# A change to a kernel

A Trainium2 kernel in raw Bass. Each change is traced through the code before it is run; then its result is given, and at the end why.

## The kernel

This version passes the check below. Parts that the changes do not touch are left out, as marked.

~~~python
from contextlib import ExitStack
import concourse.bass as bass
from concourse import mybir
F32 = mybir.dt.float32
F32R = mybir.dt.float32r
I32 = mybir.dt.int32
U32 = mybir.dt.uint32
ALU = mybir.AluOpType
ACT = mybir.ActivationFunctionType
P = 128
QUADS = 4
QS = P // QUADS
HALF = 2 * P
BANK = 512
BANKS = 5
SELECTED = 10
SPAN = 8
RING = 5
TILE_SLOTS = 2
ID_SLOTS = 10
STAGE_OF = [0, 1, 2, 1, 2, 0, 1, 0, 1, 0]
def table_chunks(rows):
    chunks = -(-rows // P)
    while rows % chunks:
        chunks += 1
    return rows // chunks, chunks
def dlrm_tower(nc, bottom, ids, sel_ids, gather_tables, select_tables, w_top1, b_top1, w_top2, b_top2, w_top3, out):
    B, D = bottom.shape
    NGA, NSEL = len(gather_tables), len(select_tables)
    NF = NGA + NSEL
    HALVES = B // HALF
    TILES = 2 * HALVES
    PAIRS = NF * (NF - 1) // 2
    H1, H2 = w_top1.shape[1], w_top2.shape[1]
    M1, M2 = H1 // P, H2 // P
    QN = HALF // QUADS
    assert D == P and w_top1.shape[0] == D + PAIRS + D and NF < QS and M1 == 4 and M2 == 2
    NG = NF - 1
    PAIR_ROWS = [min(P, PAIRS - a) for a in range(0, PAIRS, P)]
    CH = len(PAIR_ROWS)
    X_ORDER = [CH] + list(reversed(range(CH)))
    ONES = -(-PAIR_ROWS[-1] // QS) * QS
    X_ROWS = PAIR_ROWS[:-1] + [ONES + 1, D]
    PACKS = []
# ... lines 45 to 51 left out
    PACKS_OF = [len([pack for pack in PACKS if pack[3] == c]) for c in range(CH)]
    POOL_PACKS = PACKS[5::6]
    SP_PACKS, ACT_PACKS = [[pack for pack in PACKS if pack not in POOL_PACKS][n::2] for n in range(2)]
    POOL_PACKS_OF = [len([pack for pack in POOL_PACKS if pack[3] == c]) for c in range(CH)]
    assert CH == 3
    NGR = -(-NGA // 4)
    GROUPS = [list(range(g * NGA // NGR, (g + 1) * NGA // NGR)) for g in range(NGR)]
    shapes = sorted({t.shape[0] for t in select_tables})
    FOURS = []
    for rows in shapes:
        of_shape = [i for i in range(NSEL) if select_tables[i].shape[0] == rows]
        FOURS += [(of_shape[a:a + 4],) + table_chunks(rows) for a in range(0, len(of_shape), 4)]
    K = FOURS[0][1]
    assert all(k == K for _, k, _ in FOURS) and all(four[-1] - four[0] == len(four) - 1 for four, _, _ in FOURS)
    CHUNKS = [table_chunks(t.shape[0])[1] for t in select_tables]
    CHUNK_AT = [sum(CHUNKS[:i]) for i in range(NSEL)]
    TWOS = [(four[a:a + 2], k, chunks) for four, k, chunks in FOURS for a in range(0, len(four), 2)]
    TWOS = TWOS[:1] + TWOS[-1:] + TWOS[1:-2] + [([i], k, chunks) for four, k, chunks in TWOS[-2:-1] for i in four]
    TABLE_ORDER = [i for two, _, _ in TWOS for i in two]
    PIECES = [(n, a, min(BANK // D, CHUNKS[i] - a)) for n, i in enumerate(TABLE_ORDER) for a in range(0, CHUNKS[i], BANK // D)]
    SPLIT_BY = [len([1 for x, _, _ in PIECES if x <= n]) for n in range(NSEL)]
    PIECES_OF = [[p for p, (n, _, _) in enumerate(PIECES) if TABLE_ORDER[n] in two] for two, _, _ in TWOS]
    SETS = [TWOS] + [FOURS] * (HALVES - 1)
    ONEHOTS = [[(j, c) for j, (_, _, chunks) in enumerate(sets) for c in range(chunks)] for sets in SETS]
    OH_AT = [sum(len(one) for one in ONEHOTS[:h]) for h in range(HALVES + 1)]
    ROW_IDS = sorted({c for _, _, c in FOURS})
    ROW_AT = {c: sum(x for x in ROW_IDS if x < c) for c in ROW_IDS}
    GRAMS = P // QUADS // SPAN
    TWO = QUADS // 2
    SIDE = P // 2
    ROWS = SIDE + TWO * NF
    COLS = TWO * NG
    def rows_behind(h, j):
        if h:
            return range(NGR) if j == max(0, len(FOURS) - 2) else range(0)
        return range(j - 1, NGR if j == len(TWOS) - 1 else j) if 0 < j <= NGR else range(0)
    def bottom_behind(h):
        return max(0, len(FOURS) - 2) if h else len(TWOS) - 1
    assert len(TWOS) - 1 <= NGR
    SET_START = [four[0] for four, _, _ in TWOS]
    use, fill, used, upto = {}, {}, [0] * BANKS, {}
    def take(*key):
        n = use["next"] = use.get("next", -1) + 1
        use[key] = (n % BANKS, used[n % BANKS])
        used[n % BANKS] += 1
        if key[0] != "select":
            fill[key] = len(fill) + 1
    def take_mlp(h, *layers):
        for layer in layers:
            for m in range({"mlp1": 2, "mlp2": M2, "mlp3": 1}[layer]):
                take(layer, h, m)
# ... lines 103 to 128 left out
    grams = nc.dram_tensor("grams", [TILES, QUADS, NF, NG, QS], F32, kind="Internal").ap()
    with ExitStack() as ctx:
        def sb(name, shape, dt=F32):
            return ctx.enter_context(nc.sbuf_tensor(name, shape, dt))
        def sem(name):
            return ctx.enter_context(nc.semaphore(name))
        ident = sb("ident", [P, P])
# ... lines 136 to 139 left out
        tab_hi = sb("tab_hi", [P, sum(CHUNKS), D], F32R)
        tab_lo = sb("tab_lo", [P, sum(CHUNKS), D], F32R)
        emb = sb("emb", [P, TILE_SLOTS, NGA, D])
        embT = sb("embT", [P, 2, P, NF])
        inter = sb("inter", [P, COLS, QS])
        misc = sb("misc", [P, (CH + 1) * HALF])
        x_hi = sb("x_hi", [P, M1 + 2, HALF], F32R)
        x_lo = sb("x_lo", [P, M1 + 2, HALF], F32R)
        w1_hi = sb("w1_hi", [P, CH + 1, H1], F32R)
        w1_lo = sb("w1_lo", [P, CH + 1, H1], F32R)
        w2_hi = sb("w2_hi", [P, M1, H2], F32R)
        w2_lo = sb("w2_lo", [P, M1, H2], F32R)
        small = sb("small", [P, 2 * M2])
        w3, b2 = small[:, 0:M2], small[:, M2:2 * M2]
        h2 = sb("h2", [P, M2, HALF])
        y = row_id[:, 0:TILES].bitcast(F32)
        y_rows = misc[0:TILES, CH * HALF:CH * HALF + P]
        packed = misc[:, 0:CH * HALF].rearrange("p (c n) -> p c n", c=CH)
        bot = misc[:, CH * HALF:(CH + 1) * HALF].rearrange("p (b d) -> p b d", d=D)
        PAIRS_AT, ODD_AT, H1_AT = 2, M1 + 1, [3, 4, 1, 2]
        stage = [misc, inter[:, :, :].rearrange("p c n -> p (c n)"), emb[:, 1, :, :].rearrange("p f d -> p (f d)")]
        assert max(CHUNKS) * D <= min(COLS * QS, NGA * D) and D * (HALF // P) == HALF and CH == 3 and len(TABLE_ORDER) == len(STAGE_OF)
        assert all(CHUNKS[i] * D <= (CH + 1) * HALF for n, i in enumerate(TABLE_ORDER) if STAGE_OF[n] == 0)
        wide = [packed[:, 0:2, :].rearrange("p c n -> p (c n)"), h2[:, :, :].rearrange("p m n -> p (m n)")]
        W1_ORDER = [2, 0, 1]
        W1_WIDE = [0, 1, 1]
        w2_raw = [wide[1 - half].rearrange("p (c n) -> p c n", n=H2) for half in range(2)]
        ident_hi = tab_lo[0:K, CHUNK_AT[TABLE_ORDER[-1]] + CHUNKS[TABLE_ORDER[-1]] - 1, 0:K]
        assert K <= D
        work = ctx.enter_context(nc.psum_tensor("work", [P, BANKS, BANK], F32))
        row_idf = ctx.enter_context(nc.psum_tensor("row_idf", [P, sum(ROW_IDS)], F32))
        gram = ctx.enter_context(nc.psum_tensor("gram", [P, 2, SPAN, SIDE], F32))
        hi_banks = gram[:, :, :, :].rearrange("p n q c -> p n (q c)")
# ... lines 173 to 176 left out
        row_idf_ready = sem("row_idf_ready")
        ident_zeroed = sem("ident_zeroed")
        ident_ready = sem("ident_ready")
        gram_zeroed = sem("gram_zeroed")
        table_staged = [sem(f"table_staged_{i}") for i in range(1 + max(STAGE_OF))]
        table_hi = sem("table_hi")
        table_lo = sem("table_lo")
        ident_hi_ready = sem("ident_hi_ready")
        hi_copied = sem("hi_copied")
        w1_bot_loaded = sem("w1_bot_loaded")
        w1_loaded = [sem(f"w1_loaded_{c}") for c in range(CH)]
        w2_loaded = [sem(f"w2_loaded_{half}") for half in range(2)]
        w1_bot_summed = sem("w1_bot_summed")
        w1_hi_ready = sem("w1_hi_ready")
        w1_split = sem("w1_split")
        w1_padded = sem("w1_padded")
        ones_zeroed = sem("ones_zeroed")
        ones_ready = sem("ones_ready")
        w2_hi_ready = sem("w2_hi_ready")
        w2_split = sem("w2_split")
# ... lines 197 to 214 left out
        def bank(*key):
            return work[:, use[key][0], :]
        def is_filled(eng, *key):
            eng.wait_ge(filled, fill[key])
        def is_freed(eng, *key):
            eng.wait_ge(freed[use[key][0]], use[key][1] + 1)
        def freeing(*key):
            return freed[use[key][0]]
        def by_tile(*key):
            return bank(*key)[:, 0:HALF].rearrange("d (s t b) -> d t s b", s=QUADS, t=2)
        def load_packs(eng, t, packs, loaded):
            for f, g, n, c, k in packs:
                eng.dma_start(packed[k:k + n, c, t % 2 * P:(t % 2 + 1) * P].rearrange("k (s n) -> k s n", s=QUADS),
                              grams[t, :, f, g:g + n, :].rearrange("s k n -> k s n")).then_inc(loaded[c], 16)
        def load_packs_of_half(eng, h):
            both = grams[2 * h:2 * h + 2].rearrange("t s f g n -> (t s) f g n")
            for f, g, n, c, k in PACKS:
                eng.dma_start(packed[k:k + n, c, :].rearrange("k (s n) -> k s n", s=2 * QUADS),
                              both[:, f, g:g + n, :].rearrange("s k n -> k s n")).then_inc(packs_loaded[c], 16)
        @block.sync
        def _(sp):
            sp.dma_start(ids_all[:, 0:2, :], ids_v[:, 0:2, :]).then_inc(ids_loaded[0], 16)
            for n, i in enumerate(TABLE_ORDER):
                ahead = [x for x in range(n) if STAGE_OF[x] == STAGE_OF[n]]
                if ahead:
                    sp.wait_ge(table_lo, SPLIT_BY[ahead[-1]])
                k, chunks = table_chunks(select_tables[i].shape[0])
                for part in (slice(0, k // 16 * 16), slice(k // 16 * 16, k)):
                    sp.dma_start(stage[STAGE_OF[n]][part, 0:chunks * D],
                                 select_tables[i].rearrange("(p c) d -> p (c d)", c=chunks)[part, :]).then_inc(table_staged[STAGE_OF[n]], 16)
                if i in SET_START:
                    j = SET_START.index(i)
                    two = slice(i, i + len(TWOS[j][0]))
                    sp.dma_start(ids_bc[:, two, :], sel_ids[0][:, two, :].to_broadcast([P, len(TWOS[j][0]), HALF])).then_inc(ids_bc_first[j], 16)
                if n == 3:
                    sp.dma_start(ids_all[:, 2:, :], ids_v[:, 2:ID_SLOTS, :]).then_inc(ids_loaded[1], 16)
            sp.wait_ge(table_lo, len(PIECES))
            sp.dma_start(bot[:, :, :], bottom_v[0]).then_inc(bot_loaded, 16)
            sp.wait_ge(w1_padded, 1)
            sp.dma_start(wide[W1_WIDE[2]][ONES:ONES + 1, :], b_top1.rearrange("(o n) -> o n", o=1)).then_inc(w1_loaded[2], 16)
            for n, c in enumerate(W1_ORDER):
                if n:
                    sp.wait_ge(w1_split, n)
                sp.dma_start(wide[W1_WIDE[c]][0:PAIR_ROWS[c], :], w_top1[D + c * P:D + c * P + PAIR_ROWS[c], :]).then_inc(w1_loaded[c], 16)
            def load_w2(half):
                sp.wait_ge(w1_split, CH + 1 - half)
                sp.dma_start(w2_raw[half], w_top2.rearrange("(c p) n -> p c n", p=P)[:, half * 2:half * 2 + 2, :]).then_inc(w2_loaded[half], 16)
            load_w2(1)
            def store(t):
                sp.wait_ge(extracted, (t + 1) * GRAMS)
                for q in range(QUADS):
                    row, col = q // TWO * SIDE + q % TWO * NF, q % TWO * NG
                    sp.dma_start(grams[t, q, 1:NF, :, :], inter[row + 1:row + NF, col:col + NG, :]).then_inc(stored, 16)
                sp.wait_ge(stored, 16 * QUADS * (t + 1))
            for h in range(HALVES):
                if h + 1 < HALVES:
                    sp.wait_ge(onehot_ready, OH_AT[h + 1])
                    sp.dma_start(ids_bc[:, :, :], sel_ids[h + 1].to_broadcast([P, NSEL, HALF])).then_inc(ids_bc_loaded, 16)
                store(2 * h)
                if h == 0:
                    load_w2(0)
                if h + 1 == HALVES:
                    sp.wait_ge(packed_split, CH * h)
                    load_packs(sp, 2 * h, PACKS, packs_loaded)
# ... lines 279 to 287 left out
                else:
                    if h:
                        sp.wait_ge(packed_split, CH * h)
                    else:
                        sp.wait_ge(w2_split, 1)
                    load_packs_of_half(sp, h)
            is_freed(sp, "y", 0)
            sp.dma_start(out_v[0], y_rows[0:HALVES, :].rearrange("m (s b) -> m s b", s=QUADS)).then_inc(y_stored, 16)
            sp.wait_ge(y_stored, 32)
        @block.gpsimd
        def _(pool):
            for c in ROW_IDS:
                pool.iota(row_id[:, ROW_AT[c]:ROW_AT[c] + c], pattern=[[1, c]], base=0, channel_multiplier=c).then_inc(row_id_ready, 1)
            pool.wait_ge(ident_zeroed, 1)
            pool.affine_select(out=ident[:, :], in_=ident[:, :], compare_op=ALU.not_equal, fill=1.0,
                               base=0, pattern=[[-1, P]], channel_multiplier=1).then_inc(ident_ready, 1)
            pool.wait_ge(ids_loaded[0], 16)
            for t in range(TILES):
                if t == 1:
                    pool.wait_ge(table_lo, SPLIT_BY[max(n for n, to in enumerate(STAGE_OF) if to == 2)])
                if t == 2:
                    pool.wait_ge(ids_loaded[1], 16)
                if t == ID_SLOTS:
                    pool.wait_ge(ids_loaded[2], 16)
                for g, features in enumerate(GROUPS):
                    if t >= TILE_SLOTS:
                        is_filled(pool, "rows", t - TILE_SLOTS, g)
                    for f in features:
                        pool.indirect_dma_start(
                            out=emb[:, t % TILE_SLOTS, f, :], out_offset=None, in_=gather_tables[f],
                            in_offset=bass.IndirectOffsetOnAxis(ap=ids_all[:, t % ID_SLOTS, f:f + 1].bitcast(U32), axis=0),
                        ).then_inc(gathered[t % TILE_SLOTS][g], 16)
            pool.wait_ge(packed_split, CH * (HALVES - 1))
            pool.wait_ge(stored, 16 * QUADS * TILES)
            load_packs(pool, TILES - 1, POOL_PACKS, packs_pool)
        @block.tensor
        def _(pe):
            def take_bank(*key):
                b, n = use[key]
                if n:
                    pe.wait_ge(freed[b], n)
                return work[:, b, :]
            def copy_hi(pieces):
                for p in pieces:
                    n, a, count = PIECES[p]
                    at = CHUNK_AT[TABLE_ORDER[n]] + a
                    pe.wait_ge(table_hi, n + 1)
                    if p >= 2:
                        pe.wait_ge(table_lo, p - 1)
                    nc.tensor.matmul(hi_banks[0:K, p % 2, 0:count * D], ident_hi, tab_hi[0:K, at:at + count, :].rearrange("p c d -> p (c d)"),
                                     start=True, stop=True).then_inc(hi_copied, 1)
            def select(h, j):
                four, k, chunks = SETS[h][j]
                banks = [take_bank("select", h, j, b) for b in range(-(-len(four) // 2))]
                for c in range(chunks):
                    if h == 0 and c == chunks - 2 and j + 1 < len(TWOS):
                        copy_hi(PIECES_OF[j + 1][:2])
                    at = OH_AT[h] + ONEHOTS[h].index((j, c))
                    pe.wait_ge(onehot_ready, at + 1)
                    for i, f in enumerate(four):
                        if h == 0 and c == 0:
                            pe.wait_ge(table_lo, SPLIT_BY[TABLE_ORDER.index(f)])
                        out = banks[i // 2][:, i % 2 * HALF:(i % 2 + 1) * HALF]
                        for part in (tab_hi, tab_lo):
                            mm = nc.tensor.matmul(out, part[0:k, CHUNK_AT[f] + c, :], onehot[0:k, at % RING, i * HALF:(i + 1) * HALF],
                                                  start=(c == 0 and i % 2 == 0 and part is tab_hi),
                                                  stop=(c == chunks - 1 and part is tab_lo), skip_group_check=True)
                    mm.then_inc(onehot_used, 1)
            def rows(t, groups):
                for g in groups:
                    features = GROUPS[g]
                    pe.wait_ge(gathered[t % TILE_SLOTS][g], (t // TILE_SLOTS + 1) * 16 * len(features))
                    out = take_bank("rows", t, g)
                    for j, f in enumerate(features):
                        last = nc.tensor.transpose(out[:, j * P:(j + 1) * P], emb[:, t % TILE_SLOTS, f, :], ident[:, :])
                    last.then_inc(filled, 1)
            def products(t, us):
                for b, n in enumerate(upto["gram", t]):
                    pe.wait_ge(freed[b], n)
                for u in us:
                    n = t * GRAMS + u
                    if n == 0:
                        pe.wait_ge(gram_zeroed, 1)
                    if n >= 2:
                        pe.wait_ge(extracted, n - 1)
                    for q in range(SPAN):
                        a = (u * SPAN + q) * QUADS
# ... lines 375 to 379 left out
            def bottom_rows(h):
                pe.wait_ge(bot_loaded, (h + 1) * 16)
                out = take_bank("bottom", h)
                for b in range(HALF // P):
                    last = nc.tensor.transpose(out[:, b * P:(b + 1) * P], bot[:, b, :], ident[:, :])
                last.then_inc(filled, 1)
            def mlp1(h):
# ... lines 387 to 389 left out
                for n, c in enumerate(X_ORDER):
# ... lines 391 to 393 left out
                    else:
                        pe.wait_ge(packed_split, h * CH + n)
                    for m, out in enumerate(blocks):
                        cols = slice(m * P, (m + 1) * P)
# ... lines 398 to 402 left out
            def mlp2(h):
                if h == 0:
                    pe.wait_ge(weights_loaded, 16 * 2)
                    pe.wait_ge(w2_split, 2)
                for m in range(M2):
                    out = take_bank("mlp2", h, m)[:, 0:HALF]
                    for c in range(M1):
                        if m == 0:
                            is_freed(pe, "mlp1", h, c // 2)
                        cols, at = slice(m * P, (m + 1) * P), H1_AT[c]
                        nc.tensor.matmul(out, w2_hi[:, c, cols], x_hi[:, at, :], start=(c == 0), stop=False)
                        nc.tensor.matmul(out, w2_hi[:, c, cols], x_lo[:, at, :], start=False, stop=False)
                        last = nc.tensor.matmul(out, w2_lo[:, c, cols], x_hi[:, at, :], start=False, stop=(c == M1 - 1))
                    last.then_inc(filled, 1)
            def mlp3(h):
                out = take_bank("mlp3", h, 0)
                for c in range(M2):
                    is_freed(pe, "mlp2", h, c)
                    for t in range(HALF // P):
                        last = nc.tensor.matmul(out[:, t:t + 1], h2[:, c, t * P:(t + 1) * P], w3[:, c:c + 1],
                                                start=(c == 0 and t == 0), stop=(c == M2 - 1), skip_group_check=True)
                last.then_inc(filled, 1)
            pe.wait_ge(ident_ready, 1)
            pe.wait_ge(ident_hi_ready, 1)
            copy_hi(PIECES_OF[0])
            for h in range(HALVES):
                for j in range(len(SETS[h])):
                    select(h, j)
                    if h == 0 and j + 1 < len(TWOS):
                        copy_hi(PIECES_OF[j + 1][2:])
                    rows(2 * h, rows_behind(h, j))
                    if j == bottom_behind(h):
                        bottom_rows(h)
# ... lines 436 to 453 left out
            is_freed(pe, "mlp3", HALVES - 1, 0)
            nc.tensor.transpose(out[0:TILES, 0:P], y, ident[:, :]).then_inc(filled, 1)
        def rows_out(eng, copy, t, g):
            f, k = GROUPS[g][0], len(GROUPS[g])
            is_filled(eng, "rows", t, g)
            copy(embT[:, t % 2, :, f:f + k],
                 bank("rows", t, g)[:, 0:k * P].rearrange("d (f n) -> d n f", n=P)).then_inc(freeing("rows", t, g), 1)
        @block.vector
        def _(dve):
            dve.memset(ident[:, :], 0.0).then_inc(ident_zeroed, 1)
            dve.wait_ge(row_id_ready, len(ROW_IDS))
            nc.vector.tensor_copy(row_idf[:, :], row_id[:, :]).then_inc(row_idf_ready, 1)
            dve.wait_ge(row_idf_ready, 1)
            def split_piece(p):
                n, a, count = PIECES[p]
                i = TABLE_ORDER[n]
                rows = slice(CHUNK_AT[i] + a, CHUNK_AT[i] + a + count)
                dve.wait_ge(hi_copied, p + 1)
                nc.vector.tensor_tensor(tab_lo[0:K, rows, :].rearrange("p c d -> p (c d)"), stage[STAGE_OF[n]][0:K, a * D:(a + count) * D],
                                        hi_banks[0:K, p % 2, 0:count * D], ALU.subtract).then_inc(table_lo, 1)
            def one_hot(h, n):
                j, c = ONEHOTS[h][n]
                four, k, chunks = SETS[h][j]
                at = OH_AT[h] + n
                if h == 0 and c == 0:
                    dve.wait_ge(ids_bc_first[j], 16)
                elif n == 0:
                    dve.wait_ge(ids_bc_loaded, 16 * h)
                if at >= RING:
                    dve.wait_ge(onehot_used, at - RING + 1)
                width = len(four) * HALF
                nc.vector.tensor_tensor(onehot[0:k, at % RING, 0:width],
                                        ids_bc[0:k, four[0]:four[-1] + 1, :].rearrange("p i n -> p (i n)"),
                                        row_idf[0:k, ROW_AT[chunks] + c:ROW_AT[chunks] + c + 1].to_broadcast([k, width]), ALU.is_equal).then_inc(onehot_ready, 1)
            def split_w1_bottom():
                dve.wait_ge(w1_bot_loaded, 32)
                nc.vector.tensor_tensor(wide[0], wide[0], wide[1], ALU.add).then_inc(w1_bot_summed, 1)
                dve.wait_ge(w1_bot_summed, 1)
                dve.memset(packed[ONES - QS:ONES, CH - 1, :], 0.0).then_inc(ones_zeroed, 1)
                dve.memset(packed[ONES:ONES + 1, CH - 1, :], 1.0).then_inc(ones_ready, 1)
                dve.memset(wide[1][ONES - QS:ONES + 1, :], 0.0).then_inc(w1_padded, 1)
                nc.vector.tensor_copy(w1_hi[:, CH, :], wide[0]).then_inc(w1_hi_ready, 1)
                dve.wait_ge(w1_hi_ready, 1)
                nc.vector.tensor_tensor(w1_lo[:, CH, :], wide[0], w1_hi[:, CH, :].bitcast(F32), ALU.subtract).then_inc(w1_split, 1)
            def split_w1(c):
                k, raw = X_ROWS[c], wide[W1_WIDE[c]]
                dve.wait_ge(w1_loaded[c], 32 if c == 2 else 16)
                nc.vector.tensor_copy(w1_hi[0:k, c, :], raw[0:k, :]).then_inc(w1_hi_ready, 1)
                dve.wait_ge(w1_hi_ready, W1_ORDER.index(c) + 2)
                nc.vector.tensor_tensor(w1_lo[0:k, c, :], raw[0:k, :], w1_hi[0:k, c, :].bitcast(F32), ALU.subtract).then_inc(w1_split, 1)
            def split_w2(half):
                cs = slice(2 * half, 2 * half + 2)
                dve.wait_ge(w2_loaded[half], 16)
                nc.vector.tensor_copy(w2_hi[:, cs, :], w2_raw[half]).then_inc(w2_hi_ready, 1)
                dve.wait_ge(w2_hi_ready, 2 - half)
                nc.vector.tensor_tensor(w2_lo[:, cs, :], w2_raw[half], w2_hi[:, cs, :].bitcast(F32), ALU.subtract).then_inc(w2_split, 1)
            def split_h1(h):
                for b in range(M1 // 2):
                    at = H1_AT[2 * b]
                    dve.wait_ge(h1_hi_ready, h * (M1 // 2) + b + 1)
                    nc.vector.scalar_tensor_tensor(out=x_lo[:, at:at + 2, :].rearrange("p m n -> p (m n)"), in0=bank("mlp1", h, b), scalar=0.0,
                                                   in1=x_hi[:, at:at + 2, :].bitcast(F32).rearrange("p m n -> p (m n)"),
                                                   op0=ALU.max, op1=ALU.subtract).then_inc(freeing("mlp1", h, b), 1)
            def split_packed(h):
                for n, c in enumerate(X_ORDER[1:]):
                    k = X_ROWS[c]
                    dve.wait_ge(packed_hi_ready, h * CH + n + 1)
                    nc.vector.tensor_tensor(x_lo[0:k, PAIRS_AT + c, :], packed[0:k, c, :], x_hi[0:k, PAIRS_AT + c, :].bitcast(F32), ALU.subtract).then_inc(packed_split, 1)
            def split_bottom(h):
                at = h % 2 * ODD_AT
                dve.wait_ge(bottom_hi_ready, h + 1)
                nc.vector.tensor_tensor(x_lo[:, at, :].rearrange("d (t s b) -> d t s b", t=2, s=QUADS), by_tile("bottom", h),
                                        x_hi[:, at, :].bitcast(F32).rearrange("d (t s b) -> d t s b", t=2, s=QUADS), ALU.subtract).then_inc(freeing("bottom", h), 1)
            dve.wait_ge(ident_ready, 1)
            nc.vector.tensor_copy(ident_hi, ident[0:K, 0:K]).then_inc(ident_hi_ready, 1)
            for h in range(HALVES):
                for n, (j, c) in enumerate(ONEHOTS[h]):
                    if h == 0 and c == 0:
                        for p in PIECES_OF[j]:
                            split_piece(p)
                    if h == 1 and n == RING:
                        split_w2(0)
                    if h > 1 and n == RING:
                        split_h1(h - 2)
                    one_hot(h, n)
                if h == 0:
                    dve.memset(gram[P // QUADS:SIDE, :, :, :], 0.0).then_inc(gram_zeroed, 1)
                    split_w1_bottom()
                split_bottom(h)
                if h:
                    split_packed(h - 1)
                if h == 0:
                    for c in W1_ORDER[:2]:
                        split_w1(c)
                if h == HALVES - 1:
                    split_h1(h - 1)
                for g in range(1, NGR, 2):
                    rows_out(dve, nc.vector.tensor_copy, 2 * h + 1, g)
                if h == 0:
                    split_w1(W1_ORDER[2])
                    split_w2(1)
            split_packed(HALVES - 1)
            split_h1(HALVES - 1)
        @block.scalar
        def _(act):
            def round_tables(j):
                for i in TWOS[j][0]:
                    n, rows = TABLE_ORDER.index(i), slice(CHUNK_AT[i], CHUNK_AT[i] + CHUNKS[i])
                    act.wait_ge(table_staged[STAGE_OF[n]], 32 * STAGE_OF[:n + 1].count(STAGE_OF[n]))
                    nc.scalar.copy(tab_hi[0:K, rows, :].rearrange("p c d -> p (c d)"), stage[STAGE_OF[n]][0:K, 0:CHUNKS[i] * D]).then_inc(table_hi, 1)
            def load_weights():
                act.wait_ge(table_lo, len(PIECES))
                act.dma_start(wide[0], w_top1[0:D, :]).then_inc(w1_bot_loaded, 16)
                act.dma_start(wide[1], w_top1[D + PAIRS:, :]).then_inc(w1_bot_loaded, 16)
                with nc.allow_non_contiguous_dma(reason="a few hundred elements"):
                    act.dma_start(w3[:, :], w_top3.rearrange("(c p) one -> p (c one)", p=P)).then_inc(weights_loaded, 16)
                    act.dma_start(b2[:, :], b_top2.rearrange("(c p) -> p c", p=P)).then_inc(weights_loaded, 16)
            def select_out(h, j):
                four, k, chunks = SETS[h][j]
                act.wait_ge(onehot_used, OH_AT[h] + max(x for x, one in enumerate(ONEHOTS[h]) if one[0] == j) + 1)
                for b in range(-(-len(four) // 2)):
                    two = four[2 * b:2 * b + 2]
                    f, n = NGA + two[0], len(two)
                    nc.scalar.copy(embT[:, :, :, f:f + n], bank("select", h, j, b)[:, 0:n * HALF].rearrange("d (f i p) -> d i p f", f=n, p=P)
                                   ).then_inc(freeing("select", h, j, b), 1)
            def extract(t, u):
                n = t * GRAMS + u
                act.wait_ge(grammed, n + 1)
                if t:
                    act.wait_ge(stored, 16 * QUADS * t)
                nc.scalar.copy(inter[0:ROWS, :, u * SPAN:(u + 1) * SPAN],
                               gram[0:ROWS, n % 2, :, 0:COLS].rearrange("f q g -> f g q")).then_inc(extracted, 1)
            def round_packed(h):
                if h:
                    is_filled(act, "mlp2", h - 1, M2 - 1)
                else:
                    act.wait_ge(ones_zeroed, 1)
                    act.wait_ge(ones_ready, 1)
                for c in X_ORDER[1:]:
                    k = X_ROWS[c]
                    if h + 1 < HALVES:
                        act.wait_ge(packs_loaded[c], 16 * PACKS_OF[c] * (h + 1))
                    else:
                        act.wait_ge(packs_loaded[c], 16 * (PACKS_OF[c] * (h + 2) - POOL_PACKS_OF[c]))
                        act.wait_ge(packs_pool[c], 16 * POOL_PACKS_OF[c])
                    nc.scalar.copy(x_hi[0:k, PAIRS_AT + c, :], packed[0:k, c, :]).then_inc(packed_hi_ready, 1)
            def round_bottom(h):
                is_filled(act, "bottom", h)
                if h > 1:
                    is_filled(act, "mlp1", h - 2, 1)
                nc.scalar.copy(x_hi[:, h % 2 * ODD_AT, :].rearrange("d (t s b) -> d t s b", t=2, s=QUADS), by_tile("bottom", h)).then_inc(bottom_hi_ready, 1)
            def relu1(h):
                for b in range(M1 // 2):
                    at = H1_AT[2 * b]
                    is_filled(act, "mlp1", h, b)
                    nc.scalar.activation(x_hi[:, at:at + 2, :].rearrange("p m n -> p (m n)"), bank("mlp1", h, b), ACT.Relu).then_inc(h1_hi_ready, 1)
            def relu2(h):
                if h == 0:
                    act.wait_ge(weights_loaded, 16 * 2)
                for m in range(M2):
                    is_filled(act, "mlp2", h, m)
                    nc.scalar.activation(h2[:, m, :], bank("mlp2", h, m)[:, 0:HALF], ACT.Relu, bias=b2[:, m:m + 1]).then_inc(freeing("mlp2", h, m), 1)
            def result(h):
                is_filled(act, "mlp3", h, 0)
                nc.scalar.copy(y.rearrange("p (t m) -> p t m", t=2)[:, :, h], bank("mlp3", h, 0)[:, 0:HALF // P]).then_inc(freeing("mlp3", h, 0), 1)
            for h in range(HALVES):
                if h:
                    act.wait_ge(grammed, 2 * h * GRAMS)
                if h == 0:
                    round_tables(0)
                    round_tables(1)
                for j in range(len(SETS[h])):
                    select_out(h, j)
                    if h == 0:
                        if j + 2 < len(TWOS):
                            round_tables(j + 2)
                        elif j + 2 == len(TWOS):
                            load_weights()
                    for g in rows_behind(h, j):
# ... lines 633 to 666 left out
NF = 27
D = 128
def kernel(**inputs):
# ... lines 670 to 675 left out
    def take(name, a):
        a = _np.ascontiguousarray(a)
        arrays[f"in_{name}"] = a
        return nc.dram_tensor(f"in_{name}", a.shape, _mybir.dt.from_np(a.dtype), kind="ExternalInput").ap()
# ... lines 680 to 685 left out
    at = [D + a * (a - 1) // 2 + b for a, b in pairs]
# ... lines 687 to 695 left out
    out = nc.dram_tensor("out_0", (ids.shape[0], 1), F32, kind="ExternalOutput").ap()
# ... lines 697 to 700 left out
~~~

## The check

Each version is built for the chip and then run in the instruction-level simulator with its race detector on. The run must end, and the outputs must be finite and agree with the reference within bounds. A version can fail by a data race, a semaphore race, a deadlock, NaN or inf, wrong values, a read of memory that it has not written, or a refusal by the build. The simulator fills memory that was never written with NaN and refuses most reads of bytes that still belong to an earlier tile.

## Change 1, to the kernel above

~~~diff
--- before.py
+++ after.py
@@ -18,7 +18,7 @@
 RING = 5
 TILE_SLOTS = 2
 ID_SLOTS = 10
-STAGE_OF = [0, 1, 2, 1, 2, 0, 1, 0, 1, 0]
+STAGE_OF = [0, 1, 2, 3, 0, 1, 2, 3, 0, 1]
 def table_chunks(rows):
     chunks = -(-rows // P)
     while rows % chunks:
@@ -143,6 +143,8 @@
         embT = sb("embT", [P, 2, P, NF])
         inter = sb("inter", [P, COLS, QS])
         misc = sb("misc", [P, (CH + 1) * HALF])
+        with nc.sbuf_tensor("raw_hi", [P, M1 + 2, HALF], F32) as raw_hi, nc.sbuf_tensor("raw_lo", [P, M1 + 2, HALF], F32) as raw_lo:
+            pass
         x_hi = sb("x_hi", [P, M1 + 2, HALF], F32R)
         x_lo = sb("x_lo", [P, M1 + 2, HALF], F32R)
         w1_hi = sb("w1_hi", [P, CH + 1, H1], F32R)
@@ -157,15 +159,12 @@
         packed = misc[:, 0:CH * HALF].rearrange("p (c n) -> p c n", c=CH)
         bot = misc[:, CH * HALF:(CH + 1) * HALF].rearrange("p (b d) -> p b d", d=D)
         PAIRS_AT, ODD_AT, H1_AT = 2, M1 + 1, [3, 4, 1, 2]
-        stage = [misc, inter[:, :, :].rearrange("p c n -> p (c n)"), emb[:, 1, :, :].rearrange("p f d -> p (f d)")]
-        assert max(CHUNKS) * D <= min(COLS * QS, NGA * D) and D * (HALF // P) == HALF and CH == 3 and len(TABLE_ORDER) == len(STAGE_OF)
+        stage = [misc, inter[:, :, :].rearrange("p c n -> p (c n)")] + [raw[:, 1:, :].rearrange("p c n -> p (c n)") for raw in (raw_hi, raw_lo)]
+        assert max(CHUNKS) * D <= min(COLS * QS, (M1 + 1) * HALF) and D * (HALF // P) == HALF and CH == 3 and len(TABLE_ORDER) == len(STAGE_OF)
         assert all(CHUNKS[i] * D <= (CH + 1) * HALF for n, i in enumerate(TABLE_ORDER) if STAGE_OF[n] == 0)
-        wide = [packed[:, 0:2, :].rearrange("p c n -> p (c n)"), h2[:, :, :].rearrange("p m n -> p (m n)")]
-        W1_ORDER = [2, 0, 1]
-        W1_WIDE = [0, 1, 1]
-        w2_raw = [wide[1 - half].rearrange("p (c n) -> p c n", n=H2) for half in range(2)]
-        ident_hi = tab_lo[0:K, CHUNK_AT[TABLE_ORDER[-1]] + CHUNKS[TABLE_ORDER[-1]] - 1, 0:K]
-        assert K <= D
+        w1_bot = [packed[:, 0:2, :].rearrange("p c n -> p (c n)"), h2[:, :, :].rearrange("p m n -> p (m n)")]
+        w1_raw = [stage[3][:, c * H1:(c + 1) * H1] for c in range(2)] + [w1_bot[1]]
+        w2_raw = stage[2][:, 0:M1 * H2]
         work = ctx.enter_context(nc.psum_tensor("work", [P, BANKS, BANK], F32))
         row_idf = ctx.enter_context(nc.psum_tensor("row_idf", [P, sum(ROW_IDS)], F32))
         gram = ctx.enter_context(nc.psum_tensor("gram", [P, 2, SPAN, SIDE], F32))
@@ -177,15 +176,13 @@
         row_idf_ready = sem("row_idf_ready")
         ident_zeroed = sem("ident_zeroed")
         ident_ready = sem("ident_ready")
-        gram_zeroed = sem("gram_zeroed")
         table_staged = [sem(f"table_staged_{i}") for i in range(1 + max(STAGE_OF))]
         table_hi = sem("table_hi")
         table_lo = sem("table_lo")
-        ident_hi_ready = sem("ident_hi_ready")
-        hi_copied = sem("hi_copied")
+        piece_hi = sem("piece_hi")
         w1_bot_loaded = sem("w1_bot_loaded")
         w1_loaded = [sem(f"w1_loaded_{c}") for c in range(CH)]
-        w2_loaded = [sem(f"w2_loaded_{half}") for half in range(2)]
+        w2_loaded = sem("w2_loaded")
         w1_bot_summed = sem("w1_bot_summed")
         w1_hi_ready = sem("w1_hi_ready")
         w1_split = sem("w1_split")
@@ -237,6 +234,7 @@
             for n, i in enumerate(TABLE_ORDER):
                 ahead = [x for x in range(n) if STAGE_OF[x] == STAGE_OF[n]]
                 if ahead:
+                    sp.wait_ge(table_hi, ahead[-1] + 1)
                     sp.wait_ge(table_lo, SPLIT_BY[ahead[-1]])
                 k, chunks = table_chunks(select_tables[i].shape[0])
                 for part in (slice(0, k // 16 * 16), slice(k // 16 * 16, k)):
@@ -248,18 +246,18 @@
                     sp.dma_start(ids_bc[:, two, :], sel_ids[0][:, two, :].to_broadcast([P, len(TWOS[j][0]), HALF])).then_inc(ids_bc_first[j], 16)
                 if n == 3:
                     sp.dma_start(ids_all[:, 2:, :], ids_v[:, 2:ID_SLOTS, :]).then_inc(ids_loaded[1], 16)
+            raw_last = max(n for n, to in enumerate(STAGE_OF) if to > 1)
+            sp.wait_ge(table_hi, raw_last + 1)
+            sp.wait_ge(table_lo, SPLIT_BY[raw_last])
+            for c in range(2):
+                sp.dma_start(w1_raw[c], w_top1[D + c * P:D + (c + 1) * P, :]).then_inc(w1_loaded[c], 16)
+            sp.dma_start(w2_raw.rearrange("p (c n) -> p c n", n=H2), w_top2.rearrange("(c p) n -> p c n", p=P)).then_inc(w2_loaded, 16)
+            sp.wait_ge(table_hi, NSEL)
             sp.wait_ge(table_lo, len(PIECES))
             sp.dma_start(bot[:, :, :], bottom_v[0]).then_inc(bot_loaded, 16)
             sp.wait_ge(w1_padded, 1)
-            sp.dma_start(wide[W1_WIDE[2]][ONES:ONES + 1, :], b_top1.rearrange("(o n) -> o n", o=1)).then_inc(w1_loaded[2], 16)
-            for n, c in enumerate(W1_ORDER):
-                if n:
-                    sp.wait_ge(w1_split, n)
-                sp.dma_start(wide[W1_WIDE[c]][0:PAIR_ROWS[c], :], w_top1[D + c * P:D + c * P + PAIR_ROWS[c], :]).then_inc(w1_loaded[c], 16)
-            def load_w2(half):
-                sp.wait_ge(w1_split, CH + 1 - half)
-                sp.dma_start(w2_raw[half], w_top2.rearrange("(c p) n -> p c n", p=P)[:, half * 2:half * 2 + 2, :]).then_inc(w2_loaded[half], 16)
-            load_w2(1)
+            sp.dma_start(w1_raw[2][0:PAIR_ROWS[2], :], w_top1[D + 2 * P:D + PAIRS, :]).then_inc(w1_loaded[2], 16)
+            sp.dma_start(w1_raw[2][ONES:ONES + 1, :], b_top1.rearrange("(o n) -> o n", o=1)).then_inc(w1_loaded[2], 16)
             def store(t):
                 sp.wait_ge(extracted, (t + 1) * GRAMS)
                 for q in range(QUADS):
@@ -271,8 +269,6 @@
                     sp.wait_ge(onehot_ready, OH_AT[h + 1])
                     sp.dma_start(ids_bc[:, :, :], sel_ids[h + 1].to_broadcast([P, NSEL, HALF])).then_inc(ids_bc_loaded, 16)
                 store(2 * h)
-                if h == 0:
-                    load_w2(0)
                 if h + 1 == HALVES:
                     sp.wait_ge(packed_split, CH * h)
                     load_packs(sp, 2 * h, PACKS, packs_loaded)
@@ -288,8 +284,6 @@
                 else:
                     if h:
                         sp.wait_ge(packed_split, CH * h)
-                    else:
-                        sp.wait_ge(w2_split, 1)
                     load_packs_of_half(sp, h)
             is_freed(sp, "y", 0)
             sp.dma_start(out_v[0], y_rows[0:HALVES, :].rearrange("m (s b) -> m s b", s=QUADS)).then_inc(y_stored, 16)
@@ -303,8 +297,6 @@
                                base=0, pattern=[[-1, P]], channel_multiplier=1).then_inc(ident_ready, 1)
             pool.wait_ge(ids_loaded[0], 16)
             for t in range(TILES):
-                if t == 1:
-                    pool.wait_ge(table_lo, SPLIT_BY[max(n for n, to in enumerate(STAGE_OF) if to == 2)])
                 if t == 2:
                     pool.wait_ge(ids_loaded[1], 16)
                 if t == ID_SLOTS:
@@ -327,25 +319,15 @@
                 if n:
                     pe.wait_ge(freed[b], n)
                 return work[:, b, :]
-            def copy_hi(pieces):
-                for p in pieces:
-                    n, a, count = PIECES[p]
-                    at = CHUNK_AT[TABLE_ORDER[n]] + a
-                    pe.wait_ge(table_hi, n + 1)
-                    if p >= 2:
-                        pe.wait_ge(table_lo, p - 1)
-                    nc.tensor.matmul(hi_banks[0:K, p % 2, 0:count * D], ident_hi, tab_hi[0:K, at:at + count, :].rearrange("p c d -> p (c d)"),
-                                     start=True, stop=True).then_inc(hi_copied, 1)
             def select(h, j):
                 four, k, chunks = SETS[h][j]
                 banks = [take_bank("select", h, j, b) for b in range(-(-len(four) // 2))]
                 for c in range(chunks):
-                    if h == 0 and c == chunks - 2 and j + 1 < len(TWOS):
-                        copy_hi(PIECES_OF[j + 1][:2])
                     at = OH_AT[h] + ONEHOTS[h].index((j, c))
                     pe.wait_ge(onehot_ready, at + 1)
                     for i, f in enumerate(four):
                         if h == 0 and c == 0:
+                            pe.wait_ge(table_hi, TABLE_ORDER.index(f) + 1)
                             pe.wait_ge(table_lo, SPLIT_BY[TABLE_ORDER.index(f)])
                         out = banks[i // 2][:, i % 2 * HALF:(i % 2 + 1) * HALF]
                         for part in (tab_hi, tab_lo):
@@ -366,8 +348,6 @@
                     pe.wait_ge(freed[b], n)
                 for u in us:
                     n = t * GRAMS + u
-                    if n == 0:
-                        pe.wait_ge(gram_zeroed, 1)
                     if n >= 2:
                         pe.wait_ge(extracted, n - 1)
                     for q in range(SPAN):
@@ -403,7 +383,7 @@
             def mlp2(h):
                 if h == 0:
                     pe.wait_ge(weights_loaded, 16 * 2)
-                    pe.wait_ge(w2_split, 2)
+                    pe.wait_ge(w2_split, 1)
                 for m in range(M2):
                     out = take_bank("mlp2", h, m)[:, 0:HALF]
                     for c in range(M1):
@@ -423,13 +403,9 @@
                                                 start=(c == 0 and t == 0), stop=(c == M2 - 1), skip_group_check=True)
                 last.then_inc(filled, 1)
             pe.wait_ge(ident_ready, 1)
-            pe.wait_ge(ident_hi_ready, 1)
-            copy_hi(PIECES_OF[0])
             for h in range(HALVES):
                 for j in range(len(SETS[h])):
                     select(h, j)
-                    if h == 0 and j + 1 < len(TWOS):
-                        copy_hi(PIECES_OF[j + 1][2:])
                     rows(2 * h, rows_behind(h, j))
                     if j == bottom_behind(h):
                         bottom_rows(h)
@@ -468,7 +444,7 @@
                 n, a, count = PIECES[p]
                 i = TABLE_ORDER[n]
                 rows = slice(CHUNK_AT[i] + a, CHUNK_AT[i] + a + count)
-                dve.wait_ge(hi_copied, p + 1)
+                dve.wait_ge(piece_hi, p + 1)
                 nc.vector.tensor_tensor(tab_lo[0:K, rows, :].rearrange("p c d -> p (c d)"), stage[STAGE_OF[n]][0:K, a * D:(a + count) * D],
                                         hi_banks[0:K, p % 2, 0:count * D], ALU.subtract).then_inc(table_lo, 1)
             def one_hot(h, n):
@@ -487,26 +463,26 @@
                                         row_idf[0:k, ROW_AT[chunks] + c:ROW_AT[chunks] + c + 1].to_broadcast([k, width]), ALU.is_equal).then_inc(onehot_ready, 1)
             def split_w1_bottom():
                 dve.wait_ge(w1_bot_loaded, 32)
-                nc.vector.tensor_tensor(wide[0], wide[0], wide[1], ALU.add).then_inc(w1_bot_summed, 1)
+                nc.vector.tensor_tensor(w1_bot[0], w1_bot[0], w1_bot[1], ALU.add).then_inc(w1_bot_summed, 1)
                 dve.wait_ge(w1_bot_summed, 1)
+                dve.memset(w1_bot[1][ONES - QS:ONES + 1, :], 0.0).then_inc(w1_padded, 1)
                 dve.memset(packed[ONES - QS:ONES, CH - 1, :], 0.0).then_inc(ones_zeroed, 1)
                 dve.memset(packed[ONES:ONES + 1, CH - 1, :], 1.0).then_inc(ones_ready, 1)
-                dve.memset(wide[1][ONES - QS:ONES + 1, :], 0.0).then_inc(w1_padded, 1)
-                nc.vector.tensor_copy(w1_hi[:, CH, :], wide[0]).then_inc(w1_hi_ready, 1)
+                nc.vector.tensor_copy(w1_hi[:, CH, :], w1_bot[0]).then_inc(w1_hi_ready, 1)
                 dve.wait_ge(w1_hi_ready, 1)
-                nc.vector.tensor_tensor(w1_lo[:, CH, :], wide[0], w1_hi[:, CH, :].bitcast(F32), ALU.subtract).then_inc(w1_split, 1)
+                nc.vector.tensor_tensor(w1_lo[:, CH, :], w1_bot[0], w1_hi[:, CH, :].bitcast(F32), ALU.subtract).then_inc(w1_split, 1)
             def split_w1(c):
-                k, raw = X_ROWS[c], wide[W1_WIDE[c]]
+                k = X_ROWS[c]
                 dve.wait_ge(w1_loaded[c], 32 if c == 2 else 16)
-                nc.vector.tensor_copy(w1_hi[0:k, c, :], raw[0:k, :]).then_inc(w1_hi_ready, 1)
-                dve.wait_ge(w1_hi_ready, W1_ORDER.index(c) + 2)
-                nc.vector.tensor_tensor(w1_lo[0:k, c, :], raw[0:k, :], w1_hi[0:k, c, :].bitcast(F32), ALU.subtract).then_inc(w1_split, 1)
-            def split_w2(half):
-                cs = slice(2 * half, 2 * half + 2)
-                dve.wait_ge(w2_loaded[half], 16)
-                nc.vector.tensor_copy(w2_hi[:, cs, :], w2_raw[half]).then_inc(w2_hi_ready, 1)
-                dve.wait_ge(w2_hi_ready, 2 - half)
-                nc.vector.tensor_tensor(w2_lo[:, cs, :], w2_raw[half], w2_hi[:, cs, :].bitcast(F32), ALU.subtract).then_inc(w2_split, 1)
+                nc.vector.tensor_copy(w1_hi[0:k, c, :], w1_raw[c][0:k, :]).then_inc(w1_hi_ready, 1)
+                dve.wait_ge(w1_hi_ready, c + 2)
+                nc.vector.tensor_tensor(w1_lo[0:k, c, :], w1_raw[c][0:k, :], w1_hi[0:k, c, :].bitcast(F32), ALU.subtract).then_inc(w1_split, 1)
+            def split_w2():
+                dve.wait_ge(w2_loaded, 16)
+                nc.vector.tensor_copy(w2_hi[:, :, :].rearrange("p c n -> p (c n)"), w2_raw).then_inc(w2_hi_ready, 1)
+                dve.wait_ge(w2_hi_ready, 1)
+                nc.vector.tensor_tensor(w2_lo[:, :, :].rearrange("p c n -> p (c n)"), w2_raw,
+                                        w2_hi[:, :, :].bitcast(F32).rearrange("p c n -> p (c n)"), ALU.subtract).then_inc(w2_split, 1)
             def split_h1(h):
                 for b in range(M1 // 2):
                     at = H1_AT[2 * b]
@@ -524,47 +500,55 @@
                 dve.wait_ge(bottom_hi_ready, h + 1)
                 nc.vector.tensor_tensor(x_lo[:, at, :].rearrange("d (t s b) -> d t s b", t=2, s=QUADS), by_tile("bottom", h),
                                         x_hi[:, at, :].bitcast(F32).rearrange("d (t s b) -> d t s b", t=2, s=QUADS), ALU.subtract).then_inc(freeing("bottom", h), 1)
-            dve.wait_ge(ident_ready, 1)
-            nc.vector.tensor_copy(ident_hi, ident[0:K, 0:K]).then_inc(ident_hi_ready, 1)
             for h in range(HALVES):
                 for n, (j, c) in enumerate(ONEHOTS[h]):
                     if h == 0 and c == 0:
                         for p in PIECES_OF[j]:
                             split_piece(p)
-                    if h == 1 and n == RING:
-                        split_w2(0)
                     if h > 1 and n == RING:
                         split_h1(h - 2)
                     one_hot(h, n)
                 if h == 0:
-                    dve.memset(gram[P // QUADS:SIDE, :, :, :], 0.0).then_inc(gram_zeroed, 1)
                     split_w1_bottom()
                 split_bottom(h)
                 if h:
                     split_packed(h - 1)
                 if h == 0:
-                    for c in W1_ORDER[:2]:
+                    for c in range(CH):
                         split_w1(c)
                 if h == HALVES - 1:
                     split_h1(h - 1)
                 for g in range(1, NGR, 2):
                     rows_out(dve, nc.vector.tensor_copy, 2 * h + 1, g)
                 if h == 0:
-                    split_w1(W1_ORDER[2])
-                    split_w2(1)
+                    split_w2()
             split_packed(HALVES - 1)
             split_h1(HALVES - 1)
         @block.scalar
         def _(act):
-            def round_tables(j):
-                for i in TWOS[j][0]:
-                    n, rows = TABLE_ORDER.index(i), slice(CHUNK_AT[i], CHUNK_AT[i] + CHUNKS[i])
-                    act.wait_ge(table_staged[STAGE_OF[n]], 32 * STAGE_OF[:n + 1].count(STAGE_OF[n]))
-                    nc.scalar.copy(tab_hi[0:K, rows, :].rearrange("p c d -> p (c d)"), stage[STAGE_OF[n]][0:K, 0:CHUNKS[i] * D]).then_inc(table_hi, 1)
+            def round_piece(p):
+                n, a, count = PIECES[p]
+                act.wait_ge(table_staged[STAGE_OF[n]], 32 * STAGE_OF[:n + 1].count(STAGE_OF[n]))
+                if p >= 2:
+                    act.wait_ge(table_lo, p - 1)
+                nc.scalar.copy(hi_banks[0:K, p % 2, 0:count * D].bitcast(F32R), stage[STAGE_OF[n]][0:K, a * D:(a + count) * D]).then_inc(piece_hi, 1)
+            def round_table(n):
+                i = TABLE_ORDER[n]
+                rows = slice(CHUNK_AT[i], CHUNK_AT[i] + CHUNKS[i])
+                nc.scalar.copy(tab_hi[0:K, rows, :].rearrange("p c d -> p (c d)"), stage[STAGE_OF[n]][0:K, 0:CHUNKS[i] * D]).then_inc(table_hi, 1)
+            def round_first(j):
+                for p in PIECES_OF[j][:2]:
+                    round_piece(p)
+                round_table(PIECES[PIECES_OF[j][0]][0])
+            def round_others(j):
+                for p in PIECES_OF[j][2:]:
+                    round_piece(p)
+                if len(TWOS[j][0]) > 1:
+                    round_table(PIECES[PIECES_OF[j][-1]][0])
             def load_weights():
                 act.wait_ge(table_lo, len(PIECES))
-                act.dma_start(wide[0], w_top1[0:D, :]).then_inc(w1_bot_loaded, 16)
-                act.dma_start(wide[1], w_top1[D + PAIRS:, :]).then_inc(w1_bot_loaded, 16)
+                act.dma_start(w1_bot[0], w_top1[0:D, :]).then_inc(w1_bot_loaded, 16)
+                act.dma_start(w1_bot[1], w_top1[D + PAIRS:, :]).then_inc(w1_bot_loaded, 16)
                 with nc.allow_non_contiguous_dma(reason="a few hundred elements"):
                     act.dma_start(w3[:, :], w_top3.rearrange("(c p) one -> p (c one)", p=P)).then_inc(weights_loaded, 16)
                     act.dma_start(b2[:, :], b_top2.rearrange("(c p) -> p c", p=P)).then_inc(weights_loaded, 16)
@@ -589,6 +573,7 @@
                 else:
                     act.wait_ge(ones_zeroed, 1)
                     act.wait_ge(ones_ready, 1)
+                    act.wait_ge(w2_split, 1)
                 for c in X_ORDER[1:]:
                     k = X_ROWS[c]
                     if h + 1 < HALVES:
@@ -620,13 +605,16 @@
                 if h:
                     act.wait_ge(grammed, 2 * h * GRAMS)
                 if h == 0:
-                    round_tables(0)
-                    round_tables(1)
+                    round_first(0)
+                    round_others(0)
+                    round_first(1)
                 for j in range(len(SETS[h])):
+                    if h == 0 and j + 1 < len(TWOS):
+                        round_others(j + 1)
                     select_out(h, j)
                     if h == 0:
                         if j + 2 < len(TWOS):
-                            round_tables(j + 2)
+                            round_first(j + 2)
                         elif j + 2 == len(TWOS):
                             load_weights()
                     for g in rows_behind(h, j):
~~~

### Trace

1. Hunks in order.
- `STAGE_OF`: four stages, rotating 0,1,2,3.
- `raw_hi`, `raw_lo`: two F32 tensors opened and closed just before `x_hi`, `x_lo`, with the same shapes and order.
- `stage`: stages 2 and 3 become slots 1..5 of the raws. `wide`, `ident_hi` go; `w1_bot`, `w1_raw` come; `w2_raw` is redefined.
- Semaphores: `gram_zeroed`, `ident_hi_ready`, `hi_copied` go; `piece_hi` comes; `w2_loaded` becomes one.
- SP: `table_hi` waits added; w1, w2 loads moved; the `w2_split` wait before the pack loads removed.
- Pool: tile 1 no longer waits for `table_lo`.
- PE: `copy_hi` gone; `select` waits `table_hi`.
- DVE: gram memset and `ident_hi` copy gone; w1 order 0,1,2; one `split_w2`.
- ACT: `round_piece` writes `hi_banks`; `round_packed(0)` waits `w2_split`.

2. Aliasing. The raws are freed before `x_hi` is taken, so `x_hi` and `x_lo` presumably sit on their bytes. If not, they would overlay other later tensors; equal sizes and order point to exact overlap. SBUF does not grow. Stage width is 5*256 = 1280 elements. Stage 0 has 1024, stage 1 has 2*NG*32.

3. Does the build assert on chunk counts? The old stage 0 held n = 0,5,7,9, so those have at most 8 chunks. A two comes from one shape, so with six twos {0,1},{2,3},{4,5},{6,7},{8},{9}, n = 4 and 8 share shape with 5 and 9: at most 8. Only n = 2,3 could exceed 8, and the new limit is 10. Table sizes are in left-out lines; nothing printed breaks it.

4. Stage reuse. n=4 into stage 0 waits `table_hi` >= 1 and `table_lo` >= SPLIT_BY[0], covering both readers, ACT and DVE. n=9 into stage 1 waits for n=5. `table_staged` reaches 32, 64, 96; the next pair is issued only after `table_hi`, which ACT raises after its own staged wait. No increment of a later round can satisfy an earlier wait.

5. Rounding order on ACT. Pieces 0 and 1 go unguarded into banks 0 and 1; piece 2 waits `table_lo` >= 1, i.e. piece 0 subtracted. Piece p therefore never enters a bank DVE still reads, and DVE reads the other bank meanwhile. `round_table` follows a `round_piece` of its own table, so staging has been waited for. Tables are rounded in order n = 0..9: `round_first` does each two's first, `round_others` its second. A singleton is done by `round_first` alone. `table_hi` thus equals n+1 as `select` expects.

6. New operand: ACT writes PSUM as F32R, a 4-byte dtype. The Trainium skill's PSUM page allows ScalarE writes of 4-byte dtypes. DVE's subtract takes only one PSUM tensor input. Rounding to F32R occurs in the same copy kind as for `tab_hi`, so hi plus lo remains the table.

7. Deadlock? Take 4 pieces per two. ACT does pieces 0..3, then 4,5 (needing `table_lo` 3,4), then in j=0 `round_others(1)`: pieces 6,7 need `table_lo` 5,6. DVE splits 4,5 only after the one-hots of j=0; those need PE to use ring entries in `select(0,0)`, which needs `table_hi` 2 and `table_lo` 4, both present, and a fresh bank. It proceeds. Middle trip j=3: `round_others(4)` waits for DVE past the one-hots of j=3, hence `select(0,3)`. With uses s0,s1,r0,s2,r1,s3, s3 takes bank 0, freed by `select_out(0,0)` long before. Last: j=4 runs `round_others(5)`, `select_out(0,4)`, then `load_weights` waiting for all `table_lo`; all pieces are already rounded, and DVE's last split needs only `select(0,4)`. No cycle.

8. `load_weights` writes `w1_bot[0]` over stage 0 and waits only on `table_lo`. Can ACT's own `round_table(8)` still be reading? `select_out(0,4)` before it waits for `onehot_used` of j=4, and PE there first waited `table_hi` >= 9. Table 9 lies in stage 1. The read is done.

9. SP loads `w1_raw[0..1]` and `w2_raw` after `table_hi` >= 8 and `SPLIT_BY[7]`; stages 2 and 3 were last used by n=6,7. 2*512 and 4*256 both fill slots 1..4. `bot` waits for all tables. `w1_raw[2]` is `h2`: its load waits `w1_padded`, raised after `w1_bot_summed`, so the add has read it and the zero rows precede the loads. Row 95, if unloaded, is zero; row ONES gets the bias. `w1_loaded[2]` is awaited at 32.

10. When do `x_hi`, `x_lo` overwrite raw weights? Bottom uses slot 0 or 5, neither holding weights. `round_packed(0)` writes slots 2..4 only after `act.wait_ge(w2_split, 1)`. `split_packed(0)` writes `x_lo` after `packed_hi_ready`; DVE issues `split_w2` after every `split_w1`, so the w1 reads precede. `relu1` follows mlp1. Bottom of h=1 in slot 5 overwrites finished tables only.

11. Removed pack wait. `load_packs_of_half(0)` overwrites `w1_bot[0]`, and `w1_padded` is raised before DVE's last two reads of it. The packs need the stored grams of both tiles (the store of tile 1 is in left-out lines). Its products need `embT`, whose odd groups DVE writes in `rows_out` after `split_w1_bottom`. VectorE is a strict FIFO, and `split_w1` between waits on later `w1_hi_ready` values. That chain also orders the ones memsets.

12. Removed `gram_zeroed`. `extract` reads rows 0..ROWS-1, while stored rows skip the gap between TWO*NF and 64. Are gap rows initialised? Pieces 0 and 1 write rows 0:K of both banks, over 512 columns when they hold 4 chunks. With K at least 64 and such pieces the gap holds finite values that `store` never selects. The table sizes behind K and the matmuls of products are left out; no printed line makes K smaller. A memset's wait for PE's first products is replaced by `select`'s `table_lo` and `table_hi` waits, which end all `hi_banks` accesses.

13. Other removed waits. Pool's tile 1 wait guarded emb slot 1, no longer a stage. DVE no longer reads `ident`; PE still waits `ident_ready`. `inter` is written by `extract` after `grammed`, behind table 9's `table_hi` and `table_lo`. mlp1's w1 wait is left out; for chunks 2,1,0 PE waits `packed_split`, which DVE raises after all w1 splits, so the changed order is harmless. `mlp2` waits `w2_split` 1, now the whole matrix.

14. Weighing: no printed line gives a failure. The riskiest new access is the packed write over the `w2_raw` bytes, closed by `act.wait_ge(w2_split, 1)`; next are the gap rows of `gram`, initialised by the pieces. The residual doubt lies in unseen table sizes. The forecast is a pass.

Verdict before the run: it passes the check (chance of passing: 77 in 100).

### Result

The version passed the check. It also gave the right result on a Trainium2 chip.

## Why change 1 passed

A near version failed with a data race:

~~~text
RaceCondition: Single-core race (core 0)
WRITE(misc) without proper synchronization with prior op READ(misc) which is Activation instruction #3, but this WRITE is only synchronized with Activation instructions through #2. The current op is SDMA packets on HWDGE queue of SP (qSPDynamicHW) engines 0,1,2,3,4,5,6,7,8,9,10,11,12,13,14,15 (#12 on engine 0).
Prior Instruction I-6066 : ACT TensorCopy out=[dt.float32r@tab_hi_set+2560:[[10752, 125], [1, 1024]]] in=[dt.float32@misc_set:[[1024, 125], [1, 1024]]]  update:S[table_hi]++1
[cut]
~~~

From that version to this one:

~~~diff
--- before.py
+++ after.py
@@ -235,4 +235,5 @@
                 ahead = [x for x in range(n) if STAGE_OF[x] == STAGE_OF[n]]
                 if ahead:
+                    sp.wait_ge(table_hi, ahead[-1] + 1)
                     sp.wait_ge(table_lo, SPLIT_BY[ahead[-1]])
                 k, chunks = table_chunks(select_tables[i].shape[0])
@@ -246,8 +247,11 @@
                 if n == 3:
                     sp.dma_start(ids_all[:, 2:, :], ids_v[:, 2:ID_SLOTS, :]).then_inc(ids_loaded[1], 16)
-            sp.wait_ge(table_lo, SPLIT_BY[max(n for n, to in enumerate(STAGE_OF) if to == 3)])
+            raw_last = max(n for n, to in enumerate(STAGE_OF) if to > 1)
+            sp.wait_ge(table_hi, raw_last + 1)
+            sp.wait_ge(table_lo, SPLIT_BY[raw_last])
             for c in range(2):
                 sp.dma_start(w1_raw[c], w_top1[D + c * P:D + (c + 1) * P, :]).then_inc(w1_loaded[c], 16)
             sp.dma_start(w2_raw.rearrange("p (c n) -> p c n", n=H2), w_top2.rearrange("(c p) n -> p c n", p=P)).then_inc(w2_loaded, 16)
+            sp.wait_ge(table_hi, NSEL)
             sp.wait_ge(table_lo, len(PIECES))
             sp.dma_start(bot[:, :, :], bottom_v[0]).then_inc(bot_loaded, 16)
~~~

The easiest place to break it is refilling a staging buffer. Each is now read twice by ACT (by `round_piece` and by `round_table`) and once by DVE. `table_lo` follows `piece_hi`, so it proves the piece copies and the subtractions, not the later `round_table` copy. The line that covers that copy is `sp.wait_ge(table_hi, ahead[-1] + 1)`.

The near version lacked it. ACT's first instructions are pieces 0 and 1, then `round_table(0)`. `SPLIT_BY[0]` is 2, which orders ACT only through #2; the message names #3, a copy of 1024 elements from `misc` into `tab_hi` that raises `table_hi`. The writer is the n=4 refill of stage 0: n=0 comes before any read, and the n=8 refill waits for `SPLIT_BY[4]`, which orders ACT well past #2. A `bot` write would already have waited for every `table_lo`.

In the kernel before the change, `copy_hi` waited `pe.wait_ge(table_hi, n + 1)` before DVE's split, so `table_lo` implied the rounding. Removing `copy_hi` removed that implication. The second hunk supplies the same wait before the `w1_raw`, `w2_raw` and `bot` loads; a version lacking only those waits is not shown. The rule, from code and message: a wait covers a read only if its increments follow that read.

The trace in hindsight. Step 4 decided it: `table_hi` >= 1 with `table_lo` >= `SPLIT_BY[0]` covers both readers.

Step 7 is false at "Take 4 pieces per two": the message gives 10752/128 = 84 chunks, which step 3's caps allow only with 10 chunks each at n=2,3 and 8 elsewhere, so two 1 has 6 pieces and `round_others(1)` does 6 to 9. It is false again at "`round_others(4)` waits for DVE past the one-hots of j=3": two 4 is a singleton of 2 pieces, so that call issues nothing. The absence of deadlock still holds.

K is 125, settling step 12's doubt, and stage capacity in step 3 is settled. Step 7's bank order, step 11's odd-tile store and step 13's mlp1 wait rested partly on left-out lines.

To carry over. When a change takes out a relay that made one semaphore imply another, and gives a staging buffer a second reader on an engine, check that every refill of the buffer waits on an increment issued after the last read by each reader.
